# A change to a kernel

A Trainium2 kernel in raw Bass. Each change is traced through the code before it is run; then its result is given, and at the end why.

## The inputs

From the reference program:

~~~python
kernel_name = 'mk_flamingo_gated_d2_seqx_r4_17af46'
~~~

The reference program's inputs, by name, type and shape:

~~~text
x: float32 [8, 256, 512]
ctx_2048: float32 [8, 256, 512]
fside_S2_0: float32 [256]
mask_Bx1x2048_fk1: float32 [8, 1, 512]
g_xattn: float32 [2]
g_ffn: float32 [2]
L0_xattn_Wq: float32 [256, 256]
L0_xattn_bq: float32 [256]
L0_xattn_Wk: float32 [256, 256]
L0_xattn_bk: float32 [256]
L0_xattn_Wv: float32 [256, 256]
L0_xattn_bv: float32 [256]
L0_ffn_w_gate: float32 [2048, 512]
L0_ffn_w_up: float32 [2048, 512]
L0_ffn_w_down: float32 [512, 2048]
L1_xattn_k: float32 [32, 512]
L1_ffn_w_fc: float32 [2048, 512]
L1_ffn_w_proj: float32 [512, 2048]
~~~

## The kernel

This version passes the check below. Parts that the changes do not touch are left out, as marked.

~~~python
from contextlib import ExitStack
import concourse.bass as bass
from concourse import mybir
F32 = mybir.dt.float32
BF16 = mybir.dt.bfloat16
ALU = mybir.AluOpType
ACT = mybir.ActivationFunctionType
AX = mybir.AxisListType
P = 128
B = 8
C = 256
L = 512
# ... lines 13 to 63 left out
        both = planes[first:second + 1:second - first, h * P:(h + 1) * P, :]\
# ... lines 65 to 99 left out
def phase_project(core, ctx, A):
# ... lines 101 to 104 left out
    m8, r8, part8, rows8, w, bias, bv, cx, mb, ms, xn, f, part, vt, vp, wc, junk, wsum, wrun, ones, rw_tmp = core.proj
# ... lines 106 to 108 left out
    core.x_loaded = [sem(f"x_loaded{i}") for i in range(4)]
# ... lines 110 to 129 left out
    def sync(sp, load_first, load_next):
# ... lines 131 to 145 left out
        def store_parts(b, s):
            sp.wait_ge(p3_ready, nth(b, s))
            sp.dma_start(core.parts[s, b].rearrange("j (ct p) l -> p (j ct) l", p=P),
                         part[:, b % 2, s].rearrange("p j ct l -> p (j ct) l")).then_inc(qk_stored[b % 2], 16)
# ... lines 150 to 199 left out
            if b == 0:
                sp.wait_ge(rows_stored, 32)
                load_masks(core, sp, 0, 0)
            if b == 2:
                load_masks(core, sp, 0, 1)
            if b == 4:
                load_blocks(core, sp, 0, 1, range(LEAD, BLOCKS))
        load_next(sp, 1)
    def gpsimd(pool):
        n = [0]
        def step(ins):
            ins.then_inc(split_step, 1)
            n[0] += 1
            pool.wait_ge(split_step, n[0])
        nc.gpsimd.memset(vp[:, :, :, :, HD:HD + 1], 1.0).then_inc(consts_set, 1)
        pool.wait_ge(m_loaded, 16)
        step(nc.gpsimd.tensor_scalar(m8[:, 1, :], m8[:, 0, :], -1.0, NEG, ALU.add, ALU.mult))
        for side in range(2):
            src = m8[:, side, :]
            step(nc.gpsimd.tensor_copy(part8[:, side, 0, :], src))
            step(nc.gpsimd.tensor_tensor(r8[:, 2 * side, :], src, part8[:, side, 0, :], ALU.subtract))
            step(nc.gpsimd.tensor_copy(part8[:, side, 1, :], r8[:, 2 * side, :]))
            step(nc.gpsimd.tensor_tensor(part8[:, side, 2, :], r8[:, 2 * side, :], part8[:, side, 1, :],
                                         ALU.subtract))
            for j, part_j in enumerate((Q_PART, K_PART)[side]):
                step(nc.gpsimd.tensor_copy(rows8[:, side, j, :], part8[:, side, part_j, :]))
            nc.gpsimd.memset(rows8[:, side, BLOCKS:HD, :], float(side)).then_inc(rows_ready, 1)
        def rest1(b, s):
            pool.wait_ge(p1_ready, nth(b, s))
            nc.gpsimd.tensor_tensor(f[:, b % 2, s], f[:, b % 2, s], part[:, b % 2, s, 0], ALU.subtract)\
                .then_inc(r1_ready, 1)
        def rest2(b, s):
            pool.wait_ge(p2_ready, nth(b, s))
            nc.gpsimd.tensor_tensor(part[:, b % 2, s, 2], f[:, b % 2, s], part[:, b % 2, s, 1], ALU.subtract)\
                .then_inc(p3_ready, 1)
        for b in range(B):
            rest1(b, KS)
            rest2(b, KS)
            rest1(b, QS)
            rest2(b, QS)
    def scalar(act, rows_of_first_max):
        act.wait_ge(g_loaded, 32)
        nc.scalar.activation(core.tanh_g[:], core.gates[:], ACT.Tanh).then_inc(consts_set, 1)
        ln_scalar(core, act, 0)
        def sum_weights(b, m):
            if m == 0:
                act.wait_ge(wc_loaded[b % 2], 16 * (b // 2) + 16)
                if b >= 2:
                    act.wait_ge(wrun_ready, b)
            if b or m:
                act.wait_ge(wsum_ready, 3 * b + m)
            nc.scalar.activation(junk[:], wc[:, b % 2, :, m, :], ACT.Abs, accum_out=wsum[:, b % 2, m:m + 1])\
                .then_inc(wsum_ready, 1)
        def part1(b, s):
            act.wait_ge(f_ready, nth(b, s))
            if b >= 2:
                act.wait_ge(qk_stored[b % 2], 32 * (b // 2))
            nc.scalar.activation(part[:, b % 2, s, 0], f[:, b % 2, s], ACT.Copy).then_inc(p1_ready, 1)
        def part2(b, s):
            act.wait_ge(r1_ready, nth(b, s))
            nc.scalar.activation(part[:, b % 2, s, 1], f[:, b % 2, s], ACT.Copy).then_inc(p2_ready, 1)
        def normalise(b):
            if b >= 2:
                act.wait_ge(q_done, b - 1)
            for ct in range(CT):
                t = CT * b + ct
                nc.scalar.activation(xn[:, b % 2, ct, :], X[:, t, :], ACT.Identity, bias=nb[:, t:t + 1],
                                     scale=core.rstd[:, t:t + 1]).then_inc(xn_ready, 1)
        def mask_values(b):
            p = b % 2
            act.wait_ge(vt_ready, LT * (b + 1))
            if b >= 2:
                act.wait_ge(v_stored[p], 16 * (b // 2))
            for lt in range(LT):
                nc.scalar.activation(vp[:, p, lt, :, 0:HD], vt[:, p, lt].rearrange("p (h d) -> p h d", h=HEADS),
                                     ACT.Copy, scale=ms[:, b, lt:lt + 1]).then_inc(v_ready, 1)
        act.wait_ge(nb_ready, 1)
        normalise(0)
        normalise(1)
        act.wait_ge(s_loaded, 64)
# ... lines 280 to 290 stand in the diff
            part2(b, KS)
            part1(b, QS)
            if 1 <= b < B - 1:
                sum_weights(b, 1)
            part2(b, QS)
            mask_values(b)
            if b < B - 1:
                for m in range(2 if b else 0, 3):
                    sum_weights(b, m)
    def tensor(pe, ahead):
        def keys(b):
            pe.wait_ge(cx_loaded[b % RING], 16 * (b // RING) + 16)
            if b:
                pe.wait_ge(f_ready, nth(b - 1, KS))
            for ct in range(CT):
                for k in range(CT):
                    mm = nc.tensor.matmul(ps[:, 2 + ct, :], w[:, 1, k, ct * P:(ct + 1) * P],
                                          cx[:, b % RING, k, :], start=(k == 0), stop=(k == CT - 1))
            mm.then_inc(k_done, 1)
        def queries(b):
            pe.wait_ge(xn_ready, CT * (b + 1))
            if b == 0:
                pe.wait_ge(q_loaded, 16)
            else:
                pe.wait_ge(f_ready, nth(b - 1, QS))
            for ct in range(CT):
                for k in range(CT):
                    mm = nc.tensor.matmul(ps[:, ct, :], w[:, 0, k, ct * P:(ct + 1) * P], xn[:, b % 2, k, :],
                                          start=(k == 0), stop=(k == CT - 1))
            mm.then_inc(q_done, 1)
        def values(b):
            if b:
                pe.wait_ge(vt_ready, LT * b)
            for lt in range(LT):
                if lt == LT // 2:
                    ahead(pe, b, 2)
                for k in range(CT):
                    mm = nc.tensor.matmul(VP[:, lt, :], cx[:, b % RING, k, lt * P:(lt + 1) * P],
                                          w[:, 2, k, :], start=(k == 0), stop=(k == CT - 1))
            mm.then_inc(v_done, 1)
        pe.wait_ge(w_loaded, 32)
        for b in range(B):
            keys(b)
            ahead(pe, b, 0)
            if b == 0:
                values(b)
            queries(b)
            ahead(pe, b, 1)
            if b:
                values(b)
            ahead(pe, b, 3)
            if b == B - 1:
                tensor_total(pe)
    def tensor_total(pe):
        pe.wait_ge(f_ready, nth(B - 1, KS))
        pe.wait_ge(wrun_ready, B + 2)
        nc.tensor.matmul(ps[:, 2, 0:3], ones[:], wrun[:], start=True, stop=True).then_inc(wtot_ready, 1)
    def add_sums(dve, b):
        dve.wait_ge(wsum_ready, 3 * b + 3)
        dve.wait_ge(wrun_ready, b + 1)
        nc.vector.tensor_tensor(wrun[:], wrun[:], wsum[:, b % 2, :], ALU.add).then_inc(wrun_ready, 1)
    def vector(dve, ahead):
        for i in range(4):
            dve.wait_ge(core.x_loaded[i], 16)
            for t in range(4 * i, 4 * i + 4):
                row_stats(core, t)
        ln_vector(core, dve, 0)
        nc.vector.scalar_tensor_tensor(nb[:], core.mean[:], -1.0, core.rstd[:], ALU.mult, ALU.mult)\
            .then_inc(nb_ready, 1)
        def finish(b, s):
            p = b % 2
            dve.wait_ge((q_done, k_done)[s], b + 1)
            if b >= 2:
                dve.wait_ge(p3_ready, nth(b - 2, s))
            for ct in range(CT):
                ins = nc.vector.scalar_tensor_tensor(f[:, p, s, ct, :], ps[:, 2 * s + ct, :],
                                                     bias[:, s, ct:ct + 1], mb[:, p, 1 - s, :],
                                                     ALU.add, ALU.mult)
            ins.then_inc(f_ready, 1)
        def quarter(b):
            dve.wait_ge(mb_loaded[b % 2], 16 * (b // 2) + 16)
            nc.vector.tensor_scalar(mb[:, b % 2, 1, :], mb[:, b % 2, 0, :], 1.0 / HD ** 0.5, None, ALU.mult)\
                .then_inc(quarter_ready, 1)
        def values(b):
            p = b % 2
            dve.wait_ge(v_done, b + 1)
            if b >= 2:
                dve.wait_ge(v_ready, LT * (b - 1))
            for lt in range(LT):
                nc.vector.tensor_tensor(vt[:, p, lt, :], VP[:, lt, :], bv[:], ALU.add).then_inc(vt_ready, 1)
        nc.vector.memset(wrun[:], 0.0).then_inc(wrun_ready, 1)
        nc.vector.memset(core.magic, MAGIC)
        nc.vector.memset(core.warm, 0.0)
        dve.wait_ge(s_loaded, 64)
        dve.wait_ge(consts_set, 2)
        dve.wait_ge(c_loaded, 16)
        nc.vector.tensor_copy(core.ident16[:], core.ident[:]).then_inc(consts_set, 1)
        for b in range(B):
            quarter(b)
            finish(b, KS)
            if b == 0:
                values(b)
            ahead(dve, b, 0)
            dve.wait_ge(quarter_ready, b + 1)
            finish(b, QS)
            ahead(dve, b, 1)
            ahead(dve, b, 2)
            if b:
                add_sums(dve, b - 1)
            if b == B - 1:
                add_sums(dve, b)
                nc.vector.memset(ones[:], 1.0).then_inc(wrun_ready, 1)
            if b:
                values(b)
            ahead(dve, b, 3)
    def vector_total(dve):
        dve.wait_ge(wtot_ready, 1)
        nc.vector.tensor_scalar(rw_tmp[:], ps[:, 2, 0:3], 1.0 / (FF * L), None, ALU.mult).then_inc(w_step, 1)
        dve.wait_ge(w_step, 1)
        nc.vector.tensor_scalar(core.w_scale, rw_tmp[:], QEPS, None, ALU.add).then_inc(w_step, 1)
        dve.wait_ge(w_step, 2)
        nc.vector.reciprocal(core.w_recip, core.w_scale).then_inc(w_step, 1)
    last = (p3_ready, k_done, v_done, q_done, f_ready, vt_ready, wsum_ready, w_step, qk_stored, v_stored)
    return Phase(sync, gpsimd, scalar, tensor, vector), vector_total, last
def phase_attention(core, ctx, A, before):
    nc, X = core.nc, core.X
    p3_ready, k_done, v_done, q_done, f_ready, vt_ready, wsum_ready, w_step, qk_stored, v_stored = before
    DW = UH * L // P
    def sem(name):
        return ctx.enter_context(nc.semaphore(name))
    Q, K, mneg, mm16, mrow = core.Q, core.K, core.mneg, core.mm16, core.mrow
    pr, wc, inv_all, num, odd, V, mb, den, inv = core.att
    S, M, O = core.S, core.M, core.O
    RT, RT0 = M[:, 2, :].bitcast(BF16), M[:, 0, :].bitcast(BF16)
    wc_loaded = [sem(f"wc2_loaded{n}") for n in range(2)]
    w_rounded, w_clipped, w_ternary = sem("w_rounded"), sem("w_clipped"), sem("w_ternary")
    gate_ready, o_cleared = sem("gated_mask"), sem("o_cleared")
    qk_lead, qk_rest = core.qk_lead, core.qk_rest
    v_loaded = [sem(f"v_loaded{i}") for i in range(2)]
    m_placed = [sem(f"m_placed{i}") for i in range(2)]
    max_mm, max_red = sem("max_mm"), sem("max_red")
    m_parts, m_split, m_turned, mrow_ready = sem("m_parts"), sem("m_split"), sem("m_turned"), sem("mrow_ready")
    scores_done, exp_done, pv_step, u_ready = (sem(n) for n in ("scores_done", "exp_done", "pv_step", "u_ready"))
    den_out, den_placed, num_placed, inv_out, all_placed = ([sem(n + str(i)) for i in range(2)] for n in (
        "den_out", "den_placed", "num_placed", "inv_out", "all_placed"))
    inv_ready, w_ready, att_ready, x_updated = (sem(n) for n in ("inv_ready", "w_ready", "att_ready", "x_updated"))
    STEPS = 2 * LT
# ... lines 438 to 444 stand in the diff
    def tiles(k, more, more2):
        js = range(EACH * k, EACH * (k + 1))
        return [(1, HALF + j, j) if j < HALF else (2, j - HALF, j) for j in js if (more, more2)[j // HALF]]
    def place(tile):
        return tile % 2, QUAD * (tile % 2) + tile // (2 * LT), tile // 2 % LT
    def bank(j):
        return (j if j < TURN_SLOT else j + 1) % 3
    def over_batches(eng, batch):
        for b in range(B):
            batch(b, b % 2, b == 0, b == B - 1)
    def load_batch(sp, b, par):
        sp.wait_ge(v_stored[par], 16 * (b // 2 + 1))
        sp.dma_start(V[:, par].rearrange("p a h d -> p (a h d)"),
                     core.v_rows[bass.ds(b, 1)].rearrange("a p n -> p (a n)")).then_inc(v_loaded[par], 16)
        sp.dma_start(mb[:, par, :], A["mask"][bass.ds(b, 1), 0, :].to_broadcast([P, L]))\
            .then_inc(v_loaded[par], 16)
    def load_weights(sp, u, h):
        sp.dma_start(wc[:, h], A["w3"][bass.ds(u, 1)].rearrange("a p m l -> p (a m) l"))\
            .then_inc(wc_loaded[h], 16)
    def place_max(sp, v, slot, h):
        sp.wait_ge(mrow_ready, v + 1)
        for a in range(2):
            row = SIDE * (1 - a) + MAX_ROW
            sp.dma_start(Q[slot][row:row + STEP + 1:STEP, QUAD * a:QUAD * (a + 1), :], mrow[UH * a:UH * (a + 1)])\
                .then_inc(m_placed[h], 16)
    def load_first(sp):
        load_batch(sp, 0, 0)
        place_max(sp, 0, 0, 0)
    def load_next(sp, h):
        if h == 0:
            sp.wait_ge(wsum_ready, 3 * B)
            load_unit(core, sp, 1, 0)
        else:
            sp.wait_ge(k_done, B)
            sp.wait_ge(v_done, B)
            load_weights(sp, 0, 0)
            sp.wait_ge(f_ready, 2 * B)
            load_unit(core, sp, 1, 1)
            load_weights(sp, 1, 1)
    def sync(sp):
        def gather_den(u, h, b):
            sp.wait_ge(u_ready, 2 * u + 2)
            rows = core.den_rows[h].rearrange("(g two) l -> two g l", two=2)
            sp.dma_start(rows[0], num[HD:P:32, h, :]).then_inc(den_out[h], 16)
            sp.dma_start(rows[1], odd[HD:P:32, h, :]).then_inc(den_out[h], 16)
            sp.wait_ge(den_out[h], 32 * (b + 1))
            sp.dma_start(den[:, h, :], core.den_rows[h].rearrange("q (s n) -> (q s) n", n=DW))\
                .then_inc(den_placed[h], 16)
            for g in range(4):
                sp.dma_start(num[32 * g + HD:32 * g + 32, h, :], odd[32 * g:32 * g + HD, h, :])\
                    .then_inc(num_placed[h], 16)
        def store_inv(u, h):
            sp.wait_ge(inv_ready, u + 1)
            sp.dma_start(core.inv_rows[h].rearrange("q (s n) -> (q s) n", n=DW), inv[:, h, :])\
                .then_inc(inv_out[h], 16)
        def spread_inv(h, b):
            sp.wait_ge(inv_out[h], 16 * (b + 1))
            sp.dma_start(inv_all[:, h, :], core.inv_rows[h].unsqueeze(1).to_broadcast([UH, HD, L]))\
                .then_inc(all_placed[h], 16)
        def batch(b, par, first, last):
            for h in range(2):
                u = 2 * b + h
                if not last and not first:
                    sp.wait_ge(scores_done, 2 * STEPS * (u - 1))
                    load_unit(core, sp, b + 1, h)
                if not (first and h == 0):
                    gather_den(u - 1, 1 - h, b + h - 1)
                if h == 1 and not last:
                    if not first:
                        sp.wait_ge(pv_step, 2 * STEPS * b)
                        sp.wait_ge(w_ready, 2 * b)
                    load_batch(sp, b + 1, 1 - par)
                if not (first and h == 0):
                    store_inv(u - 1, 1 - h)
                if h == 0:
                    place_max(sp, u + 1, 2 * par + 1, 1)
                elif not last:
                    place_max(sp, u + 1, 2 * (1 - par), 0)
                if not (first and h == 0):
                    spread_inv(1 - h, b + h - 1)
# ... lines 525 to 539 left out
                if not (first and h == 0):
                    normalise(u - 1, 1 - h, 1 - par if h == 0 else par, b + h - 1)
                if h == 0:
                    pool.wait_ge(v_loaded[par], batch_loads(b, par))
                    nc.gpsimd.tensor_tensor(mb[:, par, :], mb[:, par, :],
                                            core.tanh_g[:, 0:1].to_broadcast([P, L]), ALU.mult)\
                        .then_inc(gate_ready, 1)
                    pool.wait_ge(gate_ready, b + 1)
                weights(u, h)
            if last:
                normalise(u, h, par, b)
        def normalise(u, h, par, b):
            pool.wait_ge(all_placed[h], 16 * (b + 1))
            nc.gpsimd.tensor_tensor(inv_all[:, h, :], inv_all[:, h, :], mb[:, par, :], ALU.mult)\
                .then_inc(w_ready, 1)
            pool.wait_ge(w_ready, u + 1)
            pool.wait_ge(num_placed[h], 64 * (b + 1))
            nc.gpsimd.tensor_tensor(num[:, h, :], num[:, h, :], inv_all[:, h, :], ALU.mult)\
                .then_inc(att_ready, 1)
            pool.wait_ge(att_ready, u + 1)
            xt = X[:, u:u + 1, :]
            nc.gpsimd.tensor_tensor(xt, xt, num[:, h:h + 1, :], ALU.add).then_inc(x_updated, 1)
        def weights(u, h):
            for m in range(3):
                pool.wait_ge(w_rounded, 3 * u + m + 1)
                nc.gpsimd.tensor_scalar(wc[:, h, m, :], wc[:, h, m, :], MAGIC + 1.0, MAGIC - 1.0,
                                        ALU.min, ALU.max).then_inc(w_clipped, 1)
            for m in range(3):
                pool.wait_ge(w_clipped, 3 * u + m + 1)
                nc.gpsimd.tensor_scalar(core.w3[:, m].rearrange("p a b -> p (a b)")[:, u * L:(u + 1) * L],
                                        wc[:, h, m, :], MAGIC, None, ALU.subtract).then_inc(w_ternary, 1)
        for b in range(B):
            batch(b, b % 2, b == 0, b == B - 1)
    def rows_of_first_max(act):
        act.wait_ge(m_turned, 1)
        nc.scalar.activation(mrow[:], RT0[0:2 * UH, 0:L], ACT.Copy).then_inc(mrow_ready, 1)
    def scalar(act):
        def rows_of_max(v, h, before):
            act.wait_ge(m_turned, v + 1)
            act.wait_ge(m_placed[1 - h], 32 * before)
            nc.scalar.activation(mrow[:], RT[0:2 * UH, 0:L], ACT.Copy).then_inc(mrow_ready, 1)
        act.wait_ge(q_done, B)
        act.wait_ge(v_done, B)
        def evacuate(u, h, G, bu):
            act.wait_ge(pv_step, STEPS * u + LT * (G + 1))
            if u == 0 and G == 0:
                for p in range(2):
                    act.wait_ge(v_stored[p], 16 * (B // 2))
            if not (isinstance(bu, int) and bu == 0):
                if G:
                    act.wait_ge(num_placed[h], 64 * bu)
                else:
                    act.wait_ge(x_updated, u - 1)
            nc.scalar.activation((odd if G else num)[:, h, :], O[:], ACT.Copy).then_inc(u_ready, 1)
        def batch(b, par, first, last):
            for h in range(2):
                u = 2 * b + h
                for k in range(STEPS):
                    n = STEPS * u + k
                    for slot in range(2):
                        act.wait_ge(scores_done, 2 * n + slot + 1)
                        if not (first and h == 0 and k < 2):
                            act.wait_ge(pv_step, n - 1)
                        nc.scalar.activation(pr[:, k % 2, 2 * slot:2 * slot + 2, :],
                                             S[:, 2 * slot:2 * slot + 2, :], ACT.Exp).then_inc(exp_done, 1)
                        if slot == 0 and k == 0 and not (first and h == 0):
                            evacuate(u - 1, 1 - h, 1, b + h - 1)
                        if slot == 0 and k == LT:
                            evacuate(u, h, 0, b)
                        if slot == 0 and k == TURN_STEP + 1 and not (last and h == 1):
                            rows_of_max(u + 1, 1 - h, b + 1)
                    if k == DEN_STEP + 1 and last and h == 1:
                        ln_scalar(core, act, 1)
                    if 1 <= k <= 3:
                        if k == 1:
                            act.wait_ge(wc_loaded[h], 16 * (b + 1))
                        nc.scalar.activation(wc[:, h, k - 1, :], wc[:, h, k - 1, :], ACT.Identity,
                                             bias=core.magic, scale=core.w_recip[:, k - 1:k])\
                            .then_inc(w_rounded, 1)
            if last:
# ... lines 620 to 627 stand in the diff
            pe.wait_ge(qk_lead[h], LEADS)
        if q == TILES // 2:
            pe.wait_ge(mrow_ready, 1)
        if q:
            pe.wait_ge(max_red, 2 * q)
        for a in range(2):
            leading_products(pe, h, (2 * q + a) % TILES, a)
# ... lines 635 to 641 stand in the diff
            mm.then_inc(m_turned, 1)
    def tensor_first(pe):
        pe.wait_ge(vt_ready, LT * B)
        for tile in range(2 * AHEAD - TILES, HALF):
            max_tile(pe, 1, 1, tile, HALF + tile)
        pe.wait_ge(o_cleared, 1)
    def leading_products(pe, slot, tile, bank_):
        a, hd, tc = place(tile)
        rows = slice(SIDE * a, SIDE * (a + 1))
        nc.tensor.matmul(M[:, bank_, :], Q[slot][rows, hd, tc * P:(tc + 1) * P], K[slot][rows, hd, :],
                         start=True, stop=True).then_inc(max_mm, 1)
    def max_tile(pe, v, slot, tile, j):
        n = TILES * v + tile
        if j == TURN_SLOT + 2:
            pe.wait_ge(mrow_ready, v)
        elif TURN_SLOT <= j < TURN_SLOT + 2:
            pe.wait_ge(max_red, n - 1)
        else:
            pe.wait_ge(max_red, n - 2)
        leading_products(pe, slot, tile, bank(j))
    def tensor(pe):
        def turn_max(v, h, more):
            pe.wait_ge(m_split, v + 1)
            if more:
                pe.wait_ge(max_red, TILES * v + HALF + TURN_SLOT - 2)
            for tc in range(LT):
                mm = nc.tensor.transpose(RT[0:2 * UH, tc * P:(tc + 1) * P], mm16[:, h, tc, :],
                                         core.ident16[:])
            mm.then_inc(m_turned, 1)
        def scores(u, slot4, k, pair, first):
            n = STEPS * u + k
            if k == 0 and not first:
                pe.wait_ge(exp_done, 2 * n)
            elif k > 0:
                pe.wait_ge(exp_done, 2 * n + pair - 1)
            for g in (2 * pair, 2 * pair + 1):
                hd = 2 * g + k // LT
                mm = nc.tensor.matmul(S[:, g, :], K[slot4][:, hd, (k % LT) * P:(k % LT + 1) * P],
                                      Q[slot4][:, hd, :], start=True, stop=True)
            mm.then_inc(scores_done, 1)
        def pv(u, par, h, k):
            G, sc = k // LT, k % LT
            pe.wait_ge(exp_done, 2 * (STEPS * u + k) + 2)
            if sc == 0:
                pe.wait_ge(u_ready, 2 * u + G)
            for g in range(4):
                mm = nc.tensor.matmul(O[32 * g:32 * g + HD + 1, :], V[:, par, sc, h * UH + 2 * g + G, :],
                                      pr[:, k % 2, g, :], start=(sc == 0), stop=(sc == LT - 1))
            mm.then_inc(pv_step, 1)
        def batch(b, par, first, last):
            for h in range(2):
                u = 2 * b + h
                start = first and h == 0
                more = not (last and h == 1)
                slot4 = 2 * par + h
                pe.wait_ge(m_placed[h], 32 * (b + 1))
                pe.wait_ge(qk_rest[slot4], RESTS * (b // 2 + 1) + CONSTS)
                for k in range(STEPS):
                    ts = tiles(k, more, not last)
                    def maxima(some):
                        for ahead, tile, j in some:
                            if j == HALF:
                                pe.wait_ge(qk_lead[(slot4 + 2) % 4], LEADS * ((b + 1) // 2 + 1))
                            max_tile(pe, u + ahead, (slot4 + ahead) % 4, tile, j)
                    if start and k == 0:
                        pe.wait_ge(w_step, 1)
                    scores(u, slot4, k, 0, start)
                    scores(u, slot4, k, 1, start)
                    maxima(ts[0:2])
                    if k == 0:
                        if not start:
                            pv(u - 1, par if h else 1 - par, 1 - h, STEPS - 1)
                        if h == 0:
                            pe.wait_ge(v_loaded[par], batch_loads(b, par))
                    else:
                        pv(u, par, h, k - 1)
                    maxima(ts[2:4])
                    if k == TURN_STEP and more:
                        turn_max(u + 1, 1 - h, not last)
            if last:
                pv(u, par, h, STEPS - 1)
        over_batches(pe, batch)
    def reduce_tile(dve, v, h, tile, bank_):
        dve.wait_ge(max_mm, TILES * v + tile + 1)
        a, hd, tc = place(tile)
        nc.vector.tensor_reduce(mneg[:, h, tc, hd:hd + 1], M[:, bank_, :],
                                AX.X, ALU.max, negate=True).then_inc(max_red, 1)
    def split_max(dve, v, h, first):
        dve.wait_ge(max_red, TILES * (v + 1))
# ... lines 731 to 738 left out
    def reduce_pair(dve, q):
        v = q // (TILES // 2)
        for a in range(2):
            reduce_tile(dve, v, v, (2 * q + a) % TILES, a)
        if q == TILES // 2 - 1:
            split_max(dve, 0, 0, True)
    def vector_ahead(dve, b, part):
        for q in ahead_pairs(b, part):
# ... lines 747 to 750 left out
    def vector_first(dve):
        for tile in range(2 * AHEAD - TILES, HALF):
# ... lines 753 to 778 left out
    after = (scores_done, exp_done, max_red, mrow_ready, u_ready, w_ternary, x_updated, STEPS, TILES)
    first = (load_first, load_next, rows_of_first_max, tensor_ahead, tensor_first, vector_ahead, vector_clear, vector_first)
# ... lines 781 to 793 left out
def phase_bitlinear(core, ctx, A, invert, att_statistics, after):
    nc, X = core.nc, core.X
    scores_done, exp_done, max_red, mrow_ready, u_ready, w_ternary, x_updated, STEPS, TILES = after
# ... lines 797 to 804 left out
    core.cT, = overlay(nc, "cT", 92 * KB, ("ctxT_sb", [P, LT, B, C], F32))
    core.cT_loaded = sem("cT_loaded")
# ... lines 807 to 835 left out
    def tensor(pe):
# ... lines 837 to 861 left out
        pe.wait_ge(max_red, TILES * ROWT)
# ... lines 863 to 1520 left out
def build(nc, A, out):
    core = Core()
    core.nc = nc
    core.parts = nc.dram_tensor("qk_parts", (2, B, 3, C, L), BF16, kind="Internal").ap()
    core.v_rows = nc.dram_tensor("v_rows", (B, P, LT * HEADS * (HD + 1)), F32, kind="Internal").ap()
    core.den_rows = nc.dram_tensor("den_rows", (2, UH, L), F32, kind="Internal").ap()
    core.inv_rows = nc.dram_tensor("inv_rows", (2, UH, L), F32, kind="Internal").ap()
    core.mask_q = nc.dram_tensor("mask_q", (HD, B, L), BF16, kind="Internal").ap()
    core.mask_k = nc.dram_tensor("mask_k", (HD, B, L), BF16, kind="Internal").ap()
    with ExitStack() as ctx:
        def sb(name, shape, dt):
            return ctx.enter_context(nc.sbuf_tensor(name, shape, dt))
        core.X = sb("X", [P, ROWT, L], F32)
        core.mean = sb("mean", [P, ROWT], F32)
        core.rstd = sb("rstd", [P, ROWT], F32)
        core.gates = sb("gates", [P, 4], F32)
        core.tanh_g = sb("tanh_g", [P, 4], F32)
        core.ident = sb("ident_sb", [P, P], F32)
        core.ident16 = sb("ident16", [P, P], BF16)
        columns = sb("columns", [P, 16], F32)
        core.warm, core.magic, core.down_gain = columns[:, 0:1], columns[:, 1:2], columns[:, 2:3]
        core.w_scale, core.w_recip = columns[:, 3:6], columns[:, 6:9]
        core.w8_scale, core.w8_max = columns[:, 9:11], columns[:, 11:13]
        core.bn = sb("bn", [P, ROWT, 6], F32)
        core.ln_tmp = sb("ln_tmp", [P, 4, ROWT], F32)
        core.stats_step, core.var_ready, core.std_ready = (ctx.enter_context(nc.semaphore(n)) for n in (
            "stats_step", "var_ready", "std_ready"))
        core.mneg = sb("mneg", [P, 2, LT, UH], F32)
        core.mm16 = sb("mm16", [P, 2, LT, 2 * UH], BF16)
        core.mrow = sb("mrow", [2 * UH, L], BF16)
        core.x_shift = sb("xa_shift", [P, ROWT], F32)
        core.qk_lead, core.qk_rest = ([ctx.enter_context(nc.semaphore(n + str(i))) for i in range(4)] for n in (
            "qk_lead", "qk_rest"))
        core.qk_stored, core.v_stored = ([ctx.enter_context(nc.semaphore(n + str(i))) for i in range(2)] for n in (
            "qk_stored", "v_stored"))
# ... lines 1556 to 1564 left out
        part, f, vt = overlay(
            nc, "proj_high", 124 * KB + KB // 2, ("qk_part", [P, 2, 2, 3, CT, L], BF16),
            ("qk_f", [P, 2, 2, CT, L], F32), ("vt", [P, 2, LT, C], F32))
        core.proj = (m8, r8, part8, rows8, w, bias, bv, cx, mb, ms, xn, f, part, vt, vp, wc, junk, wsum, wrun, ones,
# ... lines 1569 to 1576 left out
        core.att = pr, wc2, inv_all, num, odd, v_all, mb_b, den, inv
        core.w3, = overlay(nc, "w3", 124 * KB + KB // 2, ("w3", [P, 3, 4, FF], BF16))
        core.QK = [qk0, qk1, qk2, qk3]
        core.Q, core.K = [x[:, 0] for x in core.QK], [x[:, 1] for x in core.QK]
        core.w8 = core.w3[:, 0:2]
# ... lines 1582 to 1586 left out
        (load_first, load_next, rows_of_first_max, tensor_ahead, tensor_first, vector_ahead, vector_clear,
         vector_first) = first
        bt = phase_bitlinear(core, ctx, A, *tail)
        with nc.Block() as block:
# ... lines 1591 to 1601 left out
            def _(act):
                pj.scalar(act, rows_of_first_max)
# ... lines 1604 to 1657 left out
~~~

## The check

Each version is built for the chip and then run in the instruction-level simulator with its race detector on. The run must end, and the outputs must be finite and agree with the reference within bounds. A version can fail by a data race, a semaphore race, a deadlock, NaN or inf, wrong values, a read of memory that it has not written, or a refusal by the build. The simulator fills memory that was never written with NaN and refuses most reads of bytes that still belong to an earlier tile. The race detector takes semaphore waits and drains, with what follows from them, as order. Queue order serves between TensorE's matmuls and transposes, except in the row-tile case below; on another engine it does not order a compute instruction's write after an earlier compute instruction's read, whatever the distance. It also counts as data races, when nothing orders them, two engines on one PSUM bank and 32-partition quadrant, reads included; two matmuls from different row tiles of one tiling mode into one bank and quadrant; and two Pool instructions in which different Q7 cores both read or both write the same 16 partitions, the cores being counted from each operand's start partition. A wait on an engine's compute instruction covers its earlier compute instructions. Most reads of SBUF or PSUM bytes last written under another tensor's name are refused, padding included.

## Change 1, to the kernel above

~~~diff
--- before.py
+++ after.py
@@ -280,11 +280,12 @@
         for b in range(B):
             if b == B - 1:
                 sum_weights(b, 0)
-                rows_of_first_max(act)
             part1(b, KS)
             if 1 <= b < B - 1:
                 normalise(b + 1)
                 sum_weights(b, 0)
+            if b == B - 2:
+                rows_of_first_max(act)
             if b == B - 1:
                 sum_weights(b, 1)
                 sum_weights(b, 2)
@@ -438,7 +439,8 @@
     TILES = UH * LT
     EACH = TILES // STEPS
     HALF = TILES // 2
-    FIRST = 3
+    FIRST = 2
+    TURN_BATCH = FIRST + TILES // 8
     AHEAD = 4 * (B - FIRST) - 1
     STATS_STEP, DEN_STEP, TURN_STEP = 2, 4, 4
     TURN_SLOT = EACH * (TURN_STEP + 1)
@@ -620,8 +622,10 @@
                 evacuate(u, h, 1, b)
         over_batches(act, batch)
     def ahead_pairs(b, part):
-        n = 4 * (b - FIRST) + part - (b == B - 1)
-        return range(max(n, 0), n + 1) if b >= FIRST and not (b == B - 1 and part == 0) else range(0)
+        if b < FIRST or (b == TURN_BATCH and part == 0):
+            return range(0)
+        n = 4 * (b - FIRST) + part - (b >= TURN_BATCH)
+        return range(n, n + 1)
     def tensor_pair(pe, q):
         v, h = q // (TILES // 2), q // (TILES // 2)
         if q % (TILES // 2) == 0:
@@ -635,7 +639,7 @@
     def tensor_ahead(pe, b, part):
         for q in ahead_pairs(b, part):
             tensor_pair(pe, q)
-        if b == B - 1 and part == 0:
+        if b == TURN_BATCH and part == 0:
             pe.wait_ge(m_split, 1)
             for tc in range(LT):
                 mm = nc.tensor.transpose(RT0[0:2 * UH, tc * P:(tc + 1) * P], mm16[:, 0, tc, :], core.ident16[:])
~~~

### Trace

1. The diff, hunk by hunk.
- Hunk 1: `rows_of_first_max(act)` moves from the head of ScalarE batch 7 to batch 6, after `sum_weights(6, 0)`. It touches `mrow`, `RT0`, `m_turned` and `mrow_ready`.
- Hunk 2: `FIRST` goes from 3 to 2, `TURN_BATCH` is new, and `AHEAD` follows.
- Hunk 3: `ahead_pairs` skips the slot at `TURN_BATCH` part 0 in place of batch 7 part 0. It touches `M` banks 0 and 1, `max_mm`, `max_red` and `qk_lead`.
- Hunk 4: the transposes into `RT0` move to `TURN_BATCH`. They touch `m_split`, `mm16` and `m_turned`.

2. Constants. LT = 4 and STEPS = 8. `place` gives two sides of QUAD = 4 heads, so UH = 8, TILES = 32 and HALF = 16. TURN_BATCH = 2 + 4 = 6. AHEAD goes from 19 to 23.

3. Pair schedule, written (b, part).
- Old: (3,0) q0 to (6,3) q15, (7,0) turn, (7,1..3) q16 to q18.
- New: (2,0) q0 to (5,3) q15, (6,0) turn, (6,1..3) q16 to q18, (7,0..3) q19 to q22.
- The new list has 23 pairs, each once and in order. TensorE and VectorE both use `ahead_pairs`.

4. Does the tail still count correctly? Pairs 16 to 22 cover unit 1, tiles 0 to 13. `range(2 * AHEAD - TILES, HALF)` becomes `range(14, 16)`, where it was `range(6, 16)`.
- Tile 14 has j = 30. TURN_SLOT = 4·5 = 20, so it waits for `max_red` ≥ 44 and writes bank(30) = 31 % 3 = 1. Bank 1 was last filled by q22 (tile 13), whose reduce brings `max_red` to 46, so 44 alone would not cover it.
- `tensor_first` opens with `pe.wait_ge(vt_ready, LT * B)`. VectorE `values(7)` stands before `ahead(dve, 7, 3)`, so this wait does not cover the reduce of q22 either.
- The old first tile 6 has j = 22 = TURN_SLOT + 2. It waited for `mrow_ready` ≥ 1 and wrote bank(22) = 23 % 3 = 2. Tile 7 (n = 39) waited for `max_red` ≥ 37 and wrote bank 0, whose reduce gives 37. Tile 8 waited for 38 and wrote bank 1. The value 19 therefore lined up with the rotation.

5. The new tile 14, followed through. n = 46, and the branch is `pe.wait_ge(max_red, n - 2)`, that is 44.
- Pair 22 has already waited for `max_red` ≥ 2·22 = 44. The new wait passes at once.
- `leading_products(pe, h, 13, 1)` writes `M[:, 1, :]` and brings `max_mm` to 46.
- `reduce_tile` waits for `max_mm` ≥ 46, reads `M[:, 1, :]` and brings `max_red` to 46.
- The matmul for tile 14 writes `M[:, 1, :]`, all 128 partitions, with no wait for 46. No printed wait stands between `ahead(pe, 7, 3)` and this matmul except `tensor_total`'s, the `vt_ready` one and the one for 44.
- `tensor_total` waits for `f_ready` nth(7, KS) and `wrun_ready` ≥ 10. Both increments come earlier on VectorE than the reduces of q22.
- A TensorE write is thus unordered with a VectorE read of one bank and quadrant. The Trainium skill, "PSUM — Partial Sum Buffer", states that such a pair raises a collision and that colliding readers get wrong data.
- The block lines that call `tensor_first` are left out.

6. Tile 15 has j = 31, bank 32 % 3 = 2, and waits for `max_red` ≥ 45. Bank 2 is not used by the pairs, so this access is clear.

7. Is there a deadlock from the earlier start?
- q0 at (2,0) waits on `qk_lead[0]`. `load_unit(core, sp, b + 1, h)` shows that units 0 and 1 belong to batch 0, whose parts depend only on batch 0 and 1 work. The loads themselves are left out.
- q16 at (6,1) needs `qk_lead[1]` and `mrow_ready` ≥ 1. ScalarE issues `rows_of_first_max` after `part1(6, KS)`, `normalise(7)` and `sum_weights(6, 0)`.
- These need `finish(6, KS)`, `q_done` ≥ 6 and batch 5 work. The turn at (6,0) follows `keys(6)` and `m_split` ≥ 1 from (5,3). No printed wait points backward.
- The position of the `qk_lead[1]` load on the sync queue is left out.

8. `RT0` is bank 0 of `M`.
- The transposes wait for `m_split` ≥ 1, which comes after `max_red` ≥ 32.
- ScalarE reads after `m_turned` ≥ 1.
- q16 overwrites only after `pe.wait_ge(mrow_ready, 1)`.
- That chain holds as moved. `place_max(sp, 0, 0, 0)` still waits for `mrow_ready` ≥ 1.

9. Weighing. The moved turn is ordered, and no deadlock shows in the printed waits. The write of tile 14 into bank 1 against the reduce of tile 13 lacks order on every schedule. Wrong maxima would only follow from it. The forecast is a data race on `M[:, 1, :]`, at the first matmul of `tensor_first`.

Verdict before the run: it fails with a data race (chance of passing: 6 in 100).

### Result

The version failed with a data race.

~~~text
PsumBankConflict: PSUM bank conflict (core 0): PE WRITE(ps_m) and the earlier PE WRITE(ps_m) both use PSUM bank 5, partitions 0-31, and nothing orders them: the earlier instruction is PE instruction #178 and engine PE is only synchronized with PE instructions through #176. PSUM collision: two Tensor Engine matmuls from different row tiles (stationary operands at SBUF partitions 64 and 0, tiling mode 64x128) write the same PSUM bank quadrant (partitions 0-127 and 0-127) without ordering. The PE array runs different row tiles of one tiling mode concurrently; on trn2 this is NRT error 1004 (PSUM_COLLISION) at 4 or more fp32 columns per matmul and silently wrong sums at 1-2 columns.
Prior Instruction I-3147 :  PE Matmult out=[dt.float32@ps_m_set+512:[[1536, 128], [1, 512]]] in=[dt.bfloat16@qk_stack1_set+530944:[[8192, 64], [1, 512]], dt.bfloat16@qk_stack1_set+527104:[[8192, 64], [1, 128]]] start_tensor_calc=True stop_tensor_calc=True tile_size=(64, 128) tile_position=(64, 0)  update:S[max_mm]++1
Current Instruction I-3153 :  PE Matmult wait:S[max_red]>=44 out=[dt.float32@ps_m_set+512:[[1536, 128], [1, 512]]] in=[dt.bfloat16@qk_stack1_set+4608:[[8192, 64], [1, 512]], dt.bfloat16@qk_stack1_set+896:[[8192, 64], [1, 128]]] start_tensor_calc=True stop_tensor_calc=True tile_size=(64, 128) tile_position=(0, 0)  update:S[max_mm]++1
~~~

## Trying a fix

Steps 4 and 5 found it: I-3153 is tile 14, whose wait of 44 misses tile 13's reduce at 46. The message names the matmul pair: I-3147 is tile 13, rows 64 to 127, in bank 5, which is `M[:, 1, :]`. `tensor_first` must wait for 46, or `2 * AHEAD`.

~~~diff
--- before.py
+++ after.py
@@ -647,4 +647,5 @@
     def tensor_first(pe):
         pe.wait_ge(vt_ready, LT * B)
+        pe.wait_ge(max_red, 2 * AHEAD)
         for tile in range(2 * AHEAD - TILES, HALF):
             max_tile(pe, 1, 1, tile, HALF + tile)
~~~

At 46 the reduce of tile 13 has ended, and it had waited for that tile's matmul, so both accesses to bank 1 are ordered. VectorE reaches 46 from the 23 pairs alone, so no deadlock is expected. Tiles 16, 17 and 18 then wait for 46, 47 and 48, which cover the last reduces of banks 0, 1 and 2. The remaining risk lies in left-out lines such as `vector_first`, likely small. Chance of passing: 90 in 100.

The patched version passed the check.

The pass confirms that a wait for 46 before tile 14 removes the reported conflict, and that the printed chain ends without a deadlock; the patched version was not run on a chip. It cures the fault: the matmul and the reduce of tile 13 both precede the new write. It gives up the overlap of tiles 14 and 15 with that reduce. A branch for tile 14 in `max_tile` would serve as well. The change is kept whole.

## Why change 1 failed

The message states the deciding rule: matmuls from different row tiles of one tiling mode into one bank and quadrant need an order beyond queue order. Before the change, the tail's first tile went to bank 2, and the waits of the next two reached the last reduces of banks 0 and 1.

A chip is exposed too (not run). The Trainium skill, "PSUM — Partial Sum Buffer", states that both kinds of overlap raise a collision error.

The trace in hindsight. Steps 4 and 5 decided it, and both hold.

Step 5 paired the write with the VectorE reduce of tile 13. The message pairs it with tile 13's own matmul, and the trace never noted the row tiles at partitions 64 and 0. The same missing wait causes both.

Step 2 took QUAD, UH and TILES partly from left-out lines; the printed offsets and the 44 agree with them. Step 7 rested on left-out loads for `qk_lead`, and step 6 on unseen earlier users of bank 2. The patched version keeps the new schedule and passes, which settles both points for the simulator.

To carry over. When a change moves the tile at which one loop hands PSUM banks to another loop with a different rotation, recompute the bank and the wait value of the first tiles after the handover. Check that each wait reaches the last write and the last read of that bank, since queue order covers neither matmuls from different row tiles of one tiling mode nor a read by another engine.
